# A change to a kernel

A Trainium2 kernel in raw Bass. Each change is traced through the code before it is run; then its result is given, and at the end why.

## The inputs

The reference program's inputs, by name, type and shape:

~~~text
x: float32 [1250, 1024]
src: int32 [20000]
dst: int32 [20000]
edge_weight: float32 [20000]
L0_gnn_qmask: float32 [50, 60, 2]
L0_gnn_W1: float32 [1024, 512]
L0_gnn_b1: float32 [512]
L0_gnn_gate_w: float32 [4, 1024, 1]
L0_gnn_gate_b: float32 [4, 1]
L1_gnn_bias: float32 [1024]
L2_gnn_W: float32 [1024, 1024]
L2_gnn_b: float32 [1024]
L3_gnn_W: float32 [1024, 1024]
L3_gnn_a: float32 [1, 2048]
~~~

## The kernel

This version passes the check below. Parts that the changes do not touch are left out, as marked.

~~~python
from contextlib import ExitStack
import concourse.bass as bass
from concourse import mybir
ALU = mybir.AluOpType
ACT = mybir.ActivationFunctionType
AX_X = mybir.AxisListType.X
F32 = mybir.dt.float32
F32R = mybir.dt.float32r
BF16 = mybir.dt.bfloat16
F16 = mybir.dt.float16
I32 = mybir.dt.int32
I16 = mybir.dt.int16
P = 128
D = 1024
HID = 512
# ... lines 16 to 18 left out
T = -(-N // P)
NP = T * P
KT = D // P
WT_TILES = KT
SPAN = 5
WINDOWS = N // SPAN
PER_GROUP = 10
CELL_GROUPS = WINDOWS // PER_GROUP
WEIGHT_GROUPS = -(-D // (PER_GROUP * SPAN))
# ... lines 28 to 32 left out
EDGE_ROWS = E // EP // EDGE_TILES
SPARE = WINDOWS * EP - E
# ... lines 35 to 40 stand in the diff
CHUNKS = 5
GENERAL_CHUNKS = E // (EP * CHUNKS)
HALF = NP // 2
HT = T // 2
BANK = 512
# ... lines 46 to 54 left out
WIDTHS = (BANK, BANK, N - 2 * BANK)
PASSES = [(f, c) for f in range(2) for c in (0, 2, 1)]
FIRST_HALF = len(WIDTHS)
PASS_TILES = BANK // P
# ... lines 59 to 65 stand in the diff
UNITS = ([("A11", t, B11) for t in range(PAIRS)] + [("A12", t, B21) for t in range(PAIRS)] + [("S2", t, T2) for t in range(PAIRS)]
         + [("S1", t, T1) for t in range(PAIRS)] + [("S4", t, B22) for t in range(PAIRS)]
         + [unit for n in range(PAIRS + 1) for unit in ([("S3", n, T3)] if n < PAIRS else []) + ([("A22", n - 1, T4)] if n > 0 else [])])
UNIT_OF = {(kind, t): n for n, (kind, t, _) in enumerate(UNITS)}
# ... lines 70 to 83 stand in the diff
EPS_LN = 1e-5
EPS_GAT = 1e-5
SLOPE = 0.1
LOGIT_FLOOR = -887.2
KIB = 1024
def build_program(nc, x, src, dst, edge_weight, w1, b1, gate_w, gate_b, bias1, w2, b2, w3_dram, att, out):
# ... lines 90 to 92 left out
    R_Y = base
    R_W = R_Y + 80 * KIB
    R_C = R_W + 64 * KIB
    R_X = R_C + T * NP * 2
# ... lines 97 to 108 left out
    def sem(name):
        return ctx.enter_context(nc.semaphore(name))
    def sems(name, n):
        return [sem(f"{name}{i}") for i in range(n)]
    ps = ctx.enter_context(nc.psum_tensor("ps", [P, 8 * BANK], F32))
# ... lines 114 to 118 left out
    wt_dram = nc.dram_tensor("weight_rows", (NP, D), F32).ap()
    xin = [at(f"xin{b}", [P, D], F32, R_X + b * 4 * KIB) for b in range(2)]
    xres = [at(f"xres{b}", [P, D], F32, R_X + (8 + 4 * b) * KIB) for b in range(2)]
# ... lines 122 to 126 left out
    wt_raw = at("wt_raw", [P, KT, D], F32, R_W + 32 * KIB)
# ... lines 128 to 158 left out
    second_sum = at("second_sum", [P, PAIRS, HID], F32, R_C)
# ... lines 160 to 180 left out
    countT = at("countT", [P, T, NP], I16, R_C)
    count = at("count", [P, T, NP], I16, R_C)
    def packed(place):
        o = [place]
        def build(name, shape, dtype):
            size = 4 if dtype in (F32, F32R, I32) else 2
            for n in shape[1:]:
                size *= n
            offset = o[0]
            o[0] += -(-size // 32) * 32
            assert o[0] <= R_C, name
            return at(name, shape, dtype, offset)
        return build
    build = packed(R_W)
# ... lines 195 to 206 stand in the diff
    src_rows = prep("src_rows", [P, EDGE_TILES, EP], I32)
    ew_rows = prep("ew_rows", [P, EDGE_TILES, EP], F32)
# ... lines 209 to 239 left out
    count_row = [at(f"count_row{b}", [P, NP], I16, R_Y + (71 + 5 * b) * KIB) for b in range(2)]
    weight_row = [at(f"weight_row{b}", [P, D], F32, R_X + (8 + 4 * b) * KIB) for b in range(2)]
    ident = small("ident", [P, P], F32)
# ... lines 243 to 253 left out
    scale = small("scale", [P, 2], F32)
# ... lines 255 to 276 left out
    row_all = small("row_all", [P, D], F32)
# ... lines 278 to 280 left out
    consts_done = sem("consts_done")
# ... lines 282 to 294 left out
    product_read = sems("product_read", 2)
    w_landed = sems("w_landed", 4)
# ... lines 297 to 302 left out
    res_landed = sems("res_landed", 2)
    res_added = sem("res_added")
    stored = sems("stored", 2)
    class Dense:
        def __init__(self, n, norm, load):
            self.n = n
            self.norm = norm
            self.load = load
        def pairs(self, i):
            return HT * self.n + i
        def norm_pairs(self, i):
# ... lines 314 to 320 stand in the diff
    dst_chain = sem("dst_chain")
# ... lines 322 to 332 left out
    cells_ready = sem("cells_ready")
# ... lines 334 to 342 stand in the diff
    weights_stored = sems("weights_stored", 2)
# ... lines 344 to 356 left out
    gen_stored = sem("gen_stored")
# ... lines 358 to 374 left out
    half_stored = sems("half_stored", HT)
# ... lines 376 to 383 left out
    sums_read = sem("sums_read")
    w2_chain = sem("w2_chain")
# ... lines 386 to 391 stand in the diff
    unit_read = sem("unit_read")
# ... lines 393 to 432 left out
    PRODUCTS = [ps[:, (2 + 2 * b) * BANK:(4 + 2 * b) * BANK] for b in range(2)]
    PRODUCT = [None, PRODUCTS, PRODUCTS[::-1]]
    UNIT_BANK = [ps[:, n * BANK:(n + 1) * BANK] for n in BANK_OF]
    PRODUCT0 = [ps[:, (5 - b) * BANK:(6 - b) * BANK] for b in range(2)]
    COUNTS = ps[:, 0:NP]
# ... lines 438 to 445 stand in the diff
    BLOCKS = [(0, BANK), (BANK, 2 * BANK), (2 * BANK, NP)]
    SUMS = [ps[:, k * BANK:(k + 1) * BANK] for k in range(HT)]
    U_ALL = ps[:, HT * BANK:HT * BANK + HALF]
    PASS_BANKS = [[ps[:, n * BANK:(n + 2) * BANK] for n in pair] for pair in ((0, 6), (2, 4))]
# ... lines 450 to 452 left out
    W_RAW = [None, [wt_raw[:, k, :] for k in range(KT)], [w3_raw[k // (KT // 2)][:, k % (KT // 2), :] for k in range(KT)]]
    W_HI = [None, [wt_hi[:, k, :] for k in range(KT)], [w3[:, k, 0, :] for k in range(KT)]]
    W_LO = [None, [wt_lo[:, k, :] for k in range(KT)], [w3[:, k, 1, :] for k in range(KT)]]
# ... lines 456 to 461 stand in the diff
        g = PER_STEP * (t - FIRST_STEP) + place + lead
        return [g] if 0 <= g < CELL_GROUPS else []
    def tiles_behind(t, place, behind):
        g = PER_STEP * (t - FIRST_STEP) + place - behind
        return [a for a in range(T) if last_group(a) == g]
    def split_act(act, d, ks):
        for k in ks:
            if k % 2 == 0:
                act.wait_ge(w_landed[k // 2], 16 * d.load)
            nc.scalar.activation(W_HI[d.n][k], W_RAW[d.n][k], ACT.Copy).then_inc(w_hi_ready, 1)
    def split_dve(dve, d, ks):
        for k in ks:
            dve.wait_ge(w_hi_ready, KT * d.n + k + 1)
            nc.vector.tensor_tensor(W_LO[d.n][k], W_RAW[d.n][k], W_HI[d.n][k].bitcast(F32),
                                    ALU.subtract).then_inc(w_lo_ready, 1)
    def stats_dve(dve, d, i, b):
        t = 2 * i + b
        dve.wait_ge(xin_landed[b], 16 * d.norm_pairs(i + 1))
        for half in range(2):
            nc.vector.bn_stats(stats[b][:, half, :], xin[b][:, half * 512:(half + 1) * 512]).then_inc(ln_chain, 1)
        settled(dve, ln_chain, LN_STEPS * d.tiles(t) + 2)
        nc.vector.bn_aggr(mv[:, b, :], stats[b][:, :, :].rearrange("p a s -> p (a s)")).then_inc(ln_chain, 1)
        dve.wait_ge(ln_chain, LN_STEPS * d.tiles(t) + 3)
        nc.vector.tensor_scalar(shift[:, b:b + 1], mv[:, b, 0:1], -1.0, None, ALU.mult).then_inc(shift_ready, 1)
    def variance_dve(dve, d, i):
        nc.vector.tensor_scalar(variance[:, :], mv[:, :, 1], EPS_LN, None, ALU.add).then_inc(var_ready, 1)
# ... lines 488 to 516 left out
    def h_act(act, d, i, b):
        act.wait_ge(shift_ready, d.tiles(2 * i + b + 1))
        nc.scalar.activation(xin[b][:, :], xin[b][:, :], ACT.Relu, bias=shift[:, b:b + 1]).then_inc(h_ready, 1)
    def transposed_act(act, d, i, b):
        t = 2 * i + b
        act.wait_ge(h_transposed[b], d.norm_pairs(i + 1))
        nc.scalar.activation(hT_hi[b][:, :, :].rearrange("p k m -> p (k m)"), TRANSPOSED,
                             ACT.Copy).then_inc(hT_hi_ready, 1)
# ... lines 525 to 601 left out
    def sums_block(kind, t):
        tile = t if kind in ("A11", "A12", "S2", "S4") else PAIRS + t
        half = 1 if kind in ("A12", "S4", "A22") else 0
        return sums[:, tile, QK * half:QK * half + QK, :]
    def unit_sum(n):
        kind, t, _ = UNITS[n]
        if kind == "A12":
            return top_left[t % len(top_left)][:, :]
        if kind == "S4":
            return top_right[t][:, :]
# ... lines 612 to 622 stand in the diff
    @block.sync
    def _(sp):
# ... lines 625 to 630 stand in the diff
        sp.dma_start(b1_all[:, :], b1.partition_broadcast(P)).then_inc(bias_landed, 16)
        load_edges(ew_rows, edge_weight, ew_landed)
        for q in range(4):
            sp.dma_start(w1_raw[:, 2 * q:2 * q + 2, :], w1[2 * q * P:(2 * q + 2) * P, :].rearrange("(k p) n -> p k n", p=P)
                         ).then_inc(w_landed[q], 16)
        sp.dma_start(gb[:, :], gate_b.rearrange("k a -> (k a)").partition_broadcast(P)).then_inc(consts_landed, 16)
        sp.dma_start(gw[:, :], gate_w[0].rearrange("c a -> (c a)").partition_broadcast(P)).then_inc(gw_landed, 16)
        for t in range(2, T):
            n = min(P, N - t * P)
# ... lines 640 to 647 stand in the diff
            sp.sem_inc(gen_stored, 1)
            with sp.Fori(0, T) as a:
                with sp.Fori(0, GENERAL_CHUNKS) as c:
                    settled(sp, gen_used, a * GENERAL_CHUNKS + c + 1)
                    for to, of in ((ends_raw[0:EP, 0, :], src), (ends_raw[0:EP, 1, :], dst), (gen_ew[0:EP, :], edge_weight)):
                        sp.dma_start(to, of[bass.ds(c * (EP * CHUNKS), EP * CHUNKS)].rearrange("(p c) -> p c", c=CHUNKS)
# ... lines 654 to 661 stand in the diff
        for b in range(2):
            sp.wait_ge(product_ready[b], HT)
# ... lines 664 to 670 stand in the diff
                         ).then_inc(gw_landed, 16)
        d = dense[1]
        def load_x1(i):
            for b in range(2):
# ... lines 675 to 677 left out
                sp.dma_start(xin[b][:, :], x1_dram[rows(2 * i + b), :]).then_inc(xin_landed[b], 16)
# ... lines 679 to 688 left out
        for q, (to, half, cols) in enumerate(((b11, 0, 0), (b12, 0, 1), (b22, 1, 1), (b21, 1, 0))):
            sp.dma_start(to[:, :, :], w2[half * HID:(half + 1) * HID, cols * HID:(cols + 1) * HID].rearrange("(k p) n -> p k n", p=P)
                         ).then_inc(w_landed[q], 16)
# ... lines 692 to 697 left out
        d = dense[2]
        def load_w3(part):
            for q in (2 * part, 2 * part + 1):
# ... lines 701 to 708 stand in the diff
                if t < PAIRS:
# ... lines 710 to 713 left out
                sp.dma_start(xin[b][:, :], x3_dram[rows(t), :]).then_inc(xin_landed[b], 16)
        def load_count(i):
# ... lines 716 to 721 stand in the diff
            load_x3(i)
# ... lines 723 to 725 left out
        def load3(i, b):
            if i > 0:
                sp.wait_ge(gat_landed[b], 16 * i)
            sp.dma_start(res3[i % 2][b][:, :], x3_dram[rows(2 * i + b), :]).then_inc(gat_landed[b], 16)
# ... lines 730 to 749 left out
    def _(pool):
# ... lines 751 to 753 left out
        nc.gpsimd.affine_select(out=ident[:, :], in_=ones[:, :], pattern=[[-1, P]], compare_op=ALU.is_equal, fill=0.0,
                                base=0, channel_multiplier=1).then_inc(consts_done, 1)
        nc.gpsimd.memset(ones_b[:, :], 1.0).then_inc(consts_done, 1)
# ... lines 757 to 762 left out
                       allow_small_or_imprecise_dtypes=True).then_inc(firsts_done, 1)
# ... lines 764 to 771 stand in the diff
        scale_pool(pool, 0)
# ... lines 773 to 778 left out
        nc.gpsimd.tensor_tensor(left_over[0], ew_whole, part[0], ALU.subtract).then_inc(parts_chain, 1)
# ... lines 780 to 785 left out
        for a in range(T):
# ... lines 787 to 790 left out
            if a < WT_TILES:
                pool.wait_ge(weights_copied, a + 1)
                pool.dma_start(wt_dram[a * P:(a + 1) * P, :], weight_row[a % 2][:, :]).then_inc(weights_stored[a % 2], 16)
        pool.wait_ge(complete_ready, 1)
        whole = pool.value_load(complete[0:1, 0:1], min_val=0, max_val=1)
        with pool.If(whole == 0):
            for b in range(2):
                pool.wait_ge(count_stored[b], 16 * HT)
# ... lines 799 to 801 left out
            nc.gpsimd.tensor_copy(iota_h[:, :], iota_f[:, :]).then_inc(gen_consts, 1)
# ... lines 803 to 809 stand in the diff
            pool.wait_ge(product_read[t % 2], t // 2 + 1)
            pool.dma_start(x1_dram[t * P:(t + 1) * P, 0:HID], g[:, t, :], accum_op=ALU.add).then_inc(first_stored, 16)
        pool.wait_ge(first_stored, 16 * T)
        for n, t in enumerate([*range(HT), *(HT + dd for dd in LAST_SUMS)]):
            pool.wait_ge(sum_read, T * (GATES - 1) + n + 1)
            pool.dma_start(x1_dram[t * P:(t + 1) * P, HID:D], g[:, t, :], accum_op=ALU.add).then_inc(half_stored[t // 2], 16)
# ... lines 816 to 821 left out
        def store1(t):
            b = t % 2
            pool.wait_ge(product_read[b], d.pairs(t // 2 + 1))
            nc.gpsimd.tensor_tensor(xres[b][:, :], xres[b][:, :], row_all[:, :], ALU.add).then_inc(res_added, 1)
            pool.wait_ge(res_added, t + 1)
            pool.dma_start(x2_dram[rows(t), :], xres[b][:, :]).then_inc(stored[b], 16)
# ... lines 828 to 833 left out
        for t in range(T):
# ... lines 835 to 860 stand in the diff
            tile = t if kind in ("A12", "S4") else PAIRS + t
            half = 0 if kind in ("A12", "A22") else 1
# ... lines 863 to 877 stand in the diff
        pool.wait_ge(unit_done, len(UNITS))
        for b in range(2):
            pool.dma_start(att_all[b][:, :], att[0, b * D:(b + 1) * D].partition_broadcast(P)).then_inc(att_landed, 16)
# ... lines 881 to 899 left out
    def _(act):
        d = dense[0]
        def take_cells(g):
# ... lines 903 to 905 left out
            def moved(to, some, first, tiles):
                d0 = g * GROUP_NODES
                return nc.scalar.activation(
                    to[:, :, d0:d0 + GROUP_NODES].rearrange("p s (n w d) -> p n w s d", n=2, d=SPAN),
                    windows[:, :, :, first:first + tiles * SPAN].rearrange("p n w (s d) -> p n w s d", d=SPAN), ACT.Copy)
# ... lines 911 to 924 stand in the diff
            nc.scalar.activation(g[:, t, :], PRODUCT0[t % 2], ACT.Identity,
                                 scale=scale0[:, t // 2, t % 2:t % 2 + 1]).then_inc(product_read[t % 2], 1)
        def place_bias(t):
# ... lines 928 to 931 left out
            elif t > 1:
                act.wait_ge(product_read[t % 2], t // 2)
            act.wait_ge(scale_ready, t // 2 + 1)
            nc.scalar.activation(PRODUCT0[t % 2], b1_all[:, :], ACT.Identity,
                                 scale=bias_scale[:, t // 2, t % 2:t % 2 + 1]).then_inc(bias_placed, 1)
# ... lines 937 to 947 stand in the diff
        for k in range(KT):
            if k == 2:
                place_bias(0)
            if k % 2 == 0:
                act.wait_ge(w_landed[k // 2], 16)
            nc.scalar.activation(w1_hi[:, k, :], w1_raw[:, k, :], ACT.Copy).then_inc(w_hi_ready, 1)
        act.wait_ge(ends_picked, 2)
        for n in range(2):
            nc.scalar.activation(edges[0:EP, n, :], PICKED[n][0:EP, 1, :], ACT.Copy).then_inc(picked_copied, 1)
# ... lines 957 to 1005 left out
        with act.If(whole == 0):
            act.wait_ge(count_row_ready, T)
            for b in range(2):
                act.wait_ge(weights_stored[b], 16 * WT_TILES // 2)
            act.sem_inc(gen_copied, 1)
# ... lines 1011 to 1027 stand in the diff
        nc.scalar.activation(rden[:, 0, 0:1], zeros[:, 0:1], ACT.Tanh).then_inc(settles, 1)
        def g_split(t):
            nc.scalar.activation(g_hi[:, t, :], g[:, t, :], ACT.Identity,
                                 scale=dis[:, 0, t:t + 1]).then_inc(g_hi_ready, 1)
# ... lines 1032 to 1044 left out
        def half_act(q, r, h, split, last=False):
# ... lines 1046 to 1097 left out
        def hs_relu(t):
            act.wait_ge(hs_minus_ready, t + 1)
            nc.scalar.activation(hs_f[:, :, t, 1, :], xres[t % 2][:, :].rearrange("p (h n) -> p h n", n=HID), ACT.Relu,
                                 bias=hs_minus[:, t % 2:t % 2 + 1]).then_inc(hs_h_ready, 1)
# ... lines 1102 to 1104 left out
        def hs_hi_of(t):
            act.wait_ge(hs_h_ready, t + 1)
            act.wait_ge(hs_scale_ready, t // 2 + 1)
            nc.scalar.activation(hs[:, :, t, 0, :], hs_f[:, :, t, 1, :], ACT.Identity,
                                 scale=hs_scale[:, t % 2:t % 2 + 1]).then_inc(hs_hi_ready, 1)
# ... lines 1110 to 1134 left out
        def part_hi_of(n):
            kind, t, _ = UNITS[n]
# ... lines 1137 to 1150 left out
        def relu_of(n):
            act.wait_ge(unit_read, n + 1)
            nc.scalar.activation(unit_sum(n), unit_sum(n), ACT.Relu).then_inc(relu_done, 1)
# ... lines 1154 to 1178 left out
        for n in range(T * len(PASSES)):
# ... lines 1180 to 1190 left out
                w2_hi_of(*early[n])
            if n == T * (len(PASSES) - 1):
# ... lines 1193 to 1211 stand in the diff
            act.wait_ge(product_ready[b], d.pairs(i + 1))
            act.wait_ge(scale_ready, d.norm_pairs(i) + 1)
            nc.scalar.activation(y_all[:, bass.ds(t, 1), 0, :].rearrange("p a n -> p (a n)"), PRODUCT[d.n][b], ACT.Identity,
                                 scale=scale[:, b:b + 1]).then_inc(y_hi_ready, 1)
        def exps(grp, s):
            act.wait_ge(leaky_ready, T * grp + s + 1)
            nc.scalar.activation(att_e[s][:, :], att_e[s][:, :], ACT.Exp, scale=-1.0, bias=ar_minus[:, s:s + 1]).then_inc(exp_ready, 1)
        def positive(grp, s):
# ... lines 1220 to 1225 left out
            nc.scalar.activation(att_e[s][:, :], al_all[:, bass.ds(grp * GC, GC)], ACT.Relu, scale=(1.0 - SLOPE) / SLOPE,
                                 bias=ar_rest[:, s:s + 1]).then_inc(logit_ready, 1)
# ... lines 1228 to 1236 left out
        def elu_act(m, j, cols=ALL):
            act.wait_ge(gat_neg_ready, m + 1)
            nc.scalar.activation(elu_neg[j][:, cols], elu_neg[j][:, cols], ACT.Exp).then_inc(gat_exp_ready, 1)
            nc.scalar.activation(gat_sums[j][:, cols], gat_sums[j][:, cols], ACT.Relu,
                                 scale=rden[:, j, 1:2]).then_inc(gat_pos_ready, 1)
# ... lines 1242 to 1280 left out
        for q in range(2):
            end = slice(HID + q * QUARTER, HID + (q + 1) * QUARTER)
            act.wait_ge(gat_ready, T + 1 + q)
            nc.scalar.activation(elu_neg[1][:, end], LAST_QUARTERS[q], ACT.Exp, scale=rden[:, 1, 1:2]).then_inc(gat_exp_ready, 1)
# ... lines 1285 to 1291 stand in the diff
            nc.vector.tensor_copy(row_last[0:EDGE_ROWS, :], dst_rows[0:EDGE_ROWS, :, EP - 1]).then_inc(dst_chain, 1)
# ... lines 1293 to 1330 left out
        def cells(g):
# ... lines 1332 to 1347 left out
            if g < WEIGHT_GROUPS:
                dve.wait_ge(cells_chain, g + 1)
                last = nc.vector.tensor_tensor(
                    right[k][0:EP, :, CELLS:CELLS + 3 * WCELLS].rearrange("p w (n a b) -> p w n a b", n=3, b=2),
                    right[k][0:EP, :, 0:WCELLS].rearrange("p w (a b) -> p w a b", b=2).unsqueeze(2).to_broadcast([EP, PER_GROUP, 3, WCELLS // 2, 2]),
# ... lines 1353 to 1368 stand in the diff
            if isinstance(count, int) and count < T:
                dve.wait_ge(product_read[t % 2], t // 2 + 1)
            nc.vector.tensor_tensor_reduce(gate_scratch[:, :], g[:, t, :], gw[:, 0:HID], 1.0, 0.0, ALU.mult, ALU.add,
# ... lines 1372 to 1498 left out
        def half_dve(q, h, nxt, last=False):
# ... lines 1500 to 1558 left out
        d1 = dense[1]
        def residual(t):
            b = t % 2
# ... lines 1562 to 1569 stand in the diff
            hs_steps[0] += 1
        def hs_stats_of(t):
# ... lines 1572 to 1578 left out
            nc.vector.tensor_scalar(hs_minus[:, b:b + 1], hs_mv[:, b, 0:1], -1.0, None, ALU.mult).then_inc(hs_minus_ready, 1)
# ... lines 1580 to 1647 left out
        def w2_lo_of(n, j):
            dve.wait_ge(w2_hi_ready, 2 * n + j + 1)
            nc.vector.tensor_tensor(w2_piece(W2_LO, n, j), w2_piece(W2_RAW, n, j), w2_piece(W2_HI, n, j).bitcast(F32), ALU.subtract
                                    ).then_inc(w2_lo_ready, 1)
# ... lines 1652 to 1655 left out
        def part_lo_of(n):
            kind, t, _ = UNITS[n]
# ... lines 1658 to 1663 stand in the diff
            if kind == "A11":
                other = row_all[:, 0:HID]
            elif kind in ("A12", "S2", "S1", "A22"):
# ... lines 1667 to 1673 stand in the diff
            if kind == "A12" and t >= len(top_left):
                dve.wait_ge(half_stored[t - len(top_left)], 48)
            if kind == "S4" and t == 0:
                dve.wait_ge(w2_lo_ready, 2 * B22 + 2)
            if kind == "S4" and t == PAIRS - 1:
                dve.wait_ge(half_stored[0], 48)
                dve.wait_ge(half_stored[PAIRS - 1], 48)
            nc.vector.tensor_tensor(unit_sum(n), UNIT_BANK[n], other, ALU.add).then_inc(unit_read, 1)
        dve.wait_ge(loops_added, T)
        for p in range(len(PASSES)):
# ... lines 1684 to 1702 left out
            if p == len(PASSES) - 1:
                part_lo_of(1)
# ... lines 1705 to 1728 stand in the diff
            t = 2 * i + b
# ... lines 1730 to 1817 left out
        nc.vector.tensor_scalar(res[:, end], res[:, end], 1.0, None, ALU.subtract).then_inc(elu_added, 1)
        dve.wait_ge(elu_added, T + 1)
        for q in range(2):
            end = slice(HID + q * QUARTER, HID + (q + 1) * QUARTER)
            dve.wait_ge(gat_exp_ready, T + 1 + q)
            nc.vector.scalar_tensor_tensor(elu_neg[1][:, end], elu_neg[1][:, end], 1.0, res[:, end], ALU.min, ALU.add).then_inc(gat_chain, 1)
            dve.wait_ge(gat_chain, GAT_STEPS * T + 1 + q)
            dve.wait_ge(gat_pos_ready, T + 1 + q)
# ... lines 1826 to 1832 stand in the diff
            for t in range(EDGE_TILES):
# ... lines 1834 to 1855 left out
        def cells_pe(g):
# ... lines 1857 to 1862 left out
            for i in range(PER_GROUP):
# ... lines 1864 to 1872 left out
                else:
# ... lines 1874 to 1900 stand in the diff
            for dd in range(HT):
                last = nc.tensor.matmul(U_ALL[:, dd * P:(dd + 1) * P], u[:, h * HT + dd:h * HT + dd + 1].to_broadcast([P, P]), ident[:, :],
# ... lines 1903 to 2051 left out
        def unit_pe(n):
            kind, t, w = UNITS[n]
            pe.wait_ge(part_lo_ready, n + 1)
# ... lines 2055 to 2058 left out
            elif BANK_OF[n] in (2, 3, 4, 5):
                pe.wait_ge(sums_read, 2 * len(PASSES))
            else:
# ... lines 2062 to 2068 stand in the diff
                        last = nc.tensor.matmul(UNIT_BANK[n], left, right[:, k, :],
                                                start=(kind != "A22" and k == 0 and len(rights) == 2 and right is W2_HI[w]),
                                                stop=(k == QK - 1 and len(rights) == 1), skip_group_check=True)
            last.then_inc(unit_done, 1)
# ... lines 2073 to 2153 left out
~~~

## The check

Each version is built for the chip and then run in the instruction-level simulator with its race detector on. The run must end, and the outputs must be finite and agree with the reference within bounds. A version can fail by a data race, a semaphore race, a deadlock, NaN or inf, wrong values, a read of memory that it has not written, or a refusal by the build. The simulator fills memory that was never written with NaN and refuses most reads of bytes that still belong to an earlier tile.

## Change 1, to the kernel above

~~~diff
--- before.py
+++ after.py
@@ -35,6 +35,7 @@
 RING = 3
 HALF_GROUP = PER_GROUP // 2
 FIRST_STEP = 2
+TURN_LAG = 3
 LATE_TILE = FIRST_STEP + 2
 PER_STEP = 4
 LEAD = 2
@@ -59,7 +60,7 @@
 COUNT_RING = 4
 PAIRS = T // 2
 QK = KT // 2
-W2_LOAD = 3
+W2_LOAD = 10
 BLOCK_RING = 6
 BLOCK_LEAD = 3
 B11, B21, T2, T1, B22, T3, T4 = range(7)
@@ -70,14 +71,18 @@
 UNIT_BANKS = (0, 1, 6, 7, 0, 1, 6, 7, 0, 1, 2, 3, 4, 5, 2, 3, 4, 5, 2, 3, 0, 1, 4, 5, 0)
 LATE_BANKS = (1, 2, 3, 0, 1)
 BANK_OF = [LATE_BANKS[t] if kind in ("S3", "A22") else UNIT_BANKS[n] for n, (kind, t, _) in enumerate(UNITS)]
-ADDS = [("bias", 0)] + [(kind, t) for kind in ("S1", "S2", "S4") for t in range(PAIRS)] + [(kind, t) for t in range(PAIRS) for kind in ("S3", "biased")]
+ADDS = [(kind, t) for t in range(PAIRS) for kind in ("S1", "S2")] + [(kind, t) for kind in ("S4", "S3") for t in range(PAIRS)]
 ADD_OF = {add: n for n, add in enumerate(ADDS)}
 SPLIT_AT = {0: (T2, 0), 1: (T2, 1), 3: (T1, 0), 4: (T1, 1), 6: (B22, 0), 7: (B22, 1), 11: (T3, 0), 12: (T3, 1), 16: (T4, 0), 17: (T4, 1)}
 RELU_UNITS = [n for n, (kind, _, _) in enumerate(UNITS) if kind in ("A12", "S4", "S3", "A22")]
-W3_AT = {25: 0, 26: 1, 27: 2, 28: 3, 30: 4, 31: 5, 33: 6, 34: 7}
+W3_AT = {23: 0, 24: 1, 25: 2, 26: 3, 30: 4, 31: 5, 32: 6, 33: 7}
+TRANSPOSE_UNIT = 32
 W3_FREE = [(0, 0, 2 * T3 + 2), (0, 0, 2 * T1 + 2), (0, 0, 2 * T4 + 2), (22, ADD_OF["S3", 1] + 1, 0), (24, ADD_OF["S3", 3] + 1, 0),
            (28, len(ADDS), 0), (32, len(ADDS), 0), (35, len(ADDS), 0)]
 EARLY = 3
+SQUARE = 32
+QUARTERS = P // SQUARE
+GEN_STORES = 16 * (1 + QUARTERS)
 TAIL = 3
 LN_STEPS = 3
 NORM_STEPS = 4
@@ -195,12 +200,10 @@
     weights_sd = build("weights_sd", [P, KT, WEIGHT_GROUPS * GROUP_NODES], F32)
     left = [build(f"left{k}", [P, PER_GROUP, P], BF16) for k in range(RING)]
     right = [build(f"right{k}", [P, PER_GROUP, CELLS + 3 * WCELLS], BF16) for k in range(RING)]
-    count_b = [build(f"count_b{b}", [P, T, P], BF16) for b in range(2)]
     row_ids = build("row_ids", [P, WINDOWS, 2], BF16)
     cell_ids = build("cell_ids", [P, WINDOWS, 2], BF16)
     ew_ids = build("ew_ids", [P, WINDOWS, 3, 2], BF16)
     iota_b = build("iota_b", [P, P], BF16)
-    ident_b = build("ident_b", [P, P], BF16)
     b1_all = build("b1_all", [P, HID], F32)
     prep = packed(R_W)
     dst_rows = prep("dst_rows", [P, EDGE_TILES, EP], I32)
@@ -314,7 +317,7 @@
             return HT * self.norm + i
         def tiles(self, t):
             return T * self.norm + t
-    dense = [Dense(0, 0, 1), Dense(1, 1, 2), Dense(2, 2, 4)]
+    dense = [Dense(0, 0, 1), Dense(1, 1, 1 + 2 * QUARTERS), Dense(2, 2, W2_LOAD + 1)]
     dst_landed = sem("dst_landed")
     src_landed = sem("src_landed")
     ew_landed = sem("ew_landed")
@@ -334,9 +337,7 @@
     cells_used = sem("cells_used")
     counts_copied = sem("counts_copied")
     weights_taken = sem("weights_taken")
-    count_b_ready = sem("count_b_ready")
-    count_transposed = sem("count_transposed")
-    weights_transposed = sem("weights_transposed")
+    count_transposed = sems("count_transposed", 2)
     weights_copied = sem("weights_copied")
     count_row_ready = sem("count_row_ready")
     count_stored = sems("count_stored", 2)
@@ -386,6 +387,7 @@
     w2_hi_ready = sem("w2_hi_ready")
     w2_lo_ready = sem("w2_lo_ready")
     add_done = sem("add_done")
+    bias_added = sem("bias_added")
     part_hi_ready = sem("part_hi_ready")
     part_lo_ready = sem("part_lo_ready")
     unit_done = sem("unit_done")
@@ -438,8 +440,6 @@
     WEIGHTS = [ps[:, 3 * BANK:4 * BANK], ps[:, 7 * BANK:8 * BANK]]
     COUNT_T = COUNTS
     CELL_SUMS = ps[:, 0:2 * BANK].rearrange("p (n c) -> p n c", c=BANK)
-    ROWS = ps[:, 2 * BANK:4 * BANK]
-    COUNT_ROWS = ps[:, 2 * BANK:2 * BANK + NP // 2].bitcast(BF16)
     FIRST_ROWS = ps[:, 0:WINDOWS]
     PICKED = [ps[:, n * BANK:n * BANK + 2 * WINDOWS].rearrange("p (v w) -> p v w", w=WINDOWS) for n in (4, 1, 2, 3, 0)]
     MISSED = ps[:, 4 * BANK - 1:4 * BANK]
@@ -456,6 +456,10 @@
     W_PAIRS = [None, [wt_raw[:, 2 * q:2 * q + 2, :] for q in range(4)], [w3_raw[q // 2][:, q % 2 * 2:q % 2 * 2 + 2, :] for q in range(4)]]
     def rows(t):
         return bass.ds(t * P, P)
+    def by_quarter(row):
+        return row.rearrange("p (i s r) -> p s i r", i=QUARTERS, r=SQUARE)
+    def squares(rows_of, j):
+        return rows_of.rearrange("(i c) (j x) -> j c i x", c=SQUARE, j=QUARTERS)[j]
     def last_group(a):
         return -(-min((a + 1) * P, N) // GROUP_NODES) - 1
     def groups_at(t, place, lead):
@@ -612,11 +616,6 @@
         return second_sum[:, t, :] if kind in ("S1", "S3") else first_sum[:, t, :]
     def w2_piece(of, n, j):
         return of[n][:, 2 * j:2 * j + 2, :]
-    def load_weights(eng, d, dram):
-        for q in range(4):
-            eng.dma_start(W_PAIRS[d.n][q],
-                          dram[2 * q * P:(2 * q + 2) * P, :].rearrange("(k p) n -> p k n", p=P)
-                          ).then_inc(w_landed[q], 16)
     def settled(eng, semaphore, value):
         eng.wait_ge(semaphore, value)
         eng.sem_inc(settles, 1)
@@ -625,6 +624,11 @@
         sp.dma_start(xin[0][:, :], x[0:P, :]).then_inc(xin_landed[0], 16)
         def load_edges(to, of, landed):
             sp.dma_start(to[0:EDGE_ROWS, :, :], of.rearrange("(t p c) -> p t c", t=EDGE_TILES, c=EP)).then_inc(landed, 16)
+        def turn_counts(a):
+            sp.wait_ge(counts_copied, last_group(a) + 1)
+            sp.wait_ge(count_stored[a % 2], 16 * (a // 2))
+            for s in range(T):
+                sp.dma_start_transpose(count_row[a % 2][:, s * P:(s + 1) * P], countT[:, s, a * P:(a + 1) * P]).then_inc(count_transposed[a % 2], 16)
         load_edges(dst_rows, dst, dst_landed)
         sp.dma_start(xin[1][:, :], x[P:2 * P, :]).then_inc(xin_landed[1], 16)
         load_edges(src_rows, src, src_landed)
@@ -640,8 +644,15 @@
             sp.wait_ge(h_transposed[t % 2], t // 2)
             sp.dma_start(xin[t % 2][0:n, :], x[t * P:t * P + n, :]).then_inc(xin_landed[t % 2], 16)
             sp.dma_start(x1_dram[(t - 2) * P:(t - 1) * P, :], x[(t - 2) * P:(t - 1) * P, :]).then_inc(rows_stored, 16)
+            for place in range(PER_STEP):
+                for a in tiles_behind(t - TURN_LAG, place, 0):
+                    turn_counts(a)
         sp.dma_start(x1_dram[(T - 2) * P:N, :], x[(T - 2) * P:N, :]).then_inc(rows_stored, 16)
         sp.dma_start(x1_dram[N:NP, :], x[0:NP - N, :]).then_inc(rows_stored, 16)
+        for t in range(T - TURN_LAG, T):
+            for place in range(PER_STEP):
+                for a in tiles_behind(t, place, 0):
+                    turn_counts(a)
         sp.wait_ge(complete_ready, 1)
         whole = sp.value_load(complete[0:1, 0:1], min_val=0, max_val=1)
         with sp.If(whole == 0):
@@ -654,8 +665,10 @@
                                      ).then_inc(gen_landed, 16)
                 settled(sp, gen_row_ready, a + 1)
                 sp.dma_start(count_dram[rows(a), :], count_row[0][:, :]).then_inc(gen_stored, 16)
-                sp.dma_start(wt_dram[rows(a), :], weight_row[0][:, :]).then_inc(gen_stored, 16)
-                settled(sp, gen_stored, 32 * (a + 1) + 1)
+                for j in range(QUARTERS):
+                    sp.dma_start(squares(wt_dram[rows(a), :], j), weight_row[0][SQUARE * j:SQUARE * (j + 1), :].rearrange("c (i x) -> c i x", i=QUARTERS)
+                                 ).then_inc(gen_stored, 16)
+                settled(sp, gen_stored, GEN_STORES * (a + 1) + 1)
         for b in range(2):
             sp.wait_ge(weights_stored[b], 16 * WT_TILES // 2)
             sp.wait_ge(count_stored[b], 16 * HT)
@@ -664,7 +677,11 @@
         sp.wait_ge(built, 3)
         sp.wait_ge(dis_ready, 1)
         sp.dma_start(dis_dram.rearrange("(t p) -> p t", p=P), dis[:, 1, :], allow_slow_non_contiguous=True).then_inc(consts_landed, 16)
-        load_weights(sp, dense[1], wt_dram)
+        for q in range(4):
+            for k in (2 * q, 2 * q + 1):
+                for j in range(QUARTERS):
+                    sp.dma_start(wt_raw[SQUARE * j:SQUARE * (j + 1), k, :].rearrange("c (i x) -> c i x", i=QUARTERS),
+                                 squares(wt_dram[k * P:(k + 1) * P, :], j)).then_inc(w_landed[q], 16)
         with sp.Fori(0, GATES - 1) as r:
             settled(sp, gates_ready, T * (r + 1))
             sp.dma_start(gw[:, :], gate_w[bass.ds(r + 1, 1)].rearrange("k c a -> (k c a)").partition_broadcast(P)
@@ -701,8 +718,6 @@
                 sp.dma_start(W_PAIRS[2][q], w3_dram[2 * q * P:(2 * q + 2) * P, :].rearrange("(k p) n -> p k n", p=P)).then_inc(w_landed[q], 16)
         sp.wait_ge(unit_done, UNIT_OF["S1", PAIRS - 1] + 1)
         load_w3(0)
-        sp.wait_ge(unit_done, UNIT_OF["S4", PAIRS - 1] + 1)
-        load_w3(1)
         def load_x3(i):
             for b in range(2):
                 t = 2 * i + b
@@ -716,6 +731,8 @@
             sp.dma_start(count[:, bass.ds(2 * i, 2), :], count_dram[bass.ds(2 * i * P, 2 * P), :].rearrange("(t p) s -> p t s", p=P)
                          ).then_inc(count_landed, 16)
         load_x3(0)
+        sp.wait_ge(unit_done, UNIT_OF["S4", PAIRS - 1] + 1)
+        load_w3(1)
         load_x3(1)
         sp.wait_ge(w_lo_ready, KT * 3)
         for i in range(2, HT):
@@ -764,8 +781,6 @@
         nc.gpsimd.iota(iota_b[:, :], [[1, P]], base=0, channel_multiplier=0,
                        allow_small_or_imprecise_dtypes=True).then_inc(firsts_done, 1)
         nc.gpsimd.memset(countT[:, :, N:NP], 0).then_inc(firsts_done, 1)
-        pool.wait_ge(consts_done, 3)
-        nc.gpsimd.tensor_copy(ident_b[:, :], ident[:, :]).then_inc(consts_done, 1)
         pool.wait_ge(src_landed, 16)
         nc.gpsimd.tensor_copy(src_h[0:EDGE_ROWS, :, :], src_rows[0:EDGE_ROWS, :, :]).then_inc(src_ready, 1)
         pool.wait_ge(firsts_done, 1)
@@ -803,7 +818,7 @@
             with pool.Fori(0, T) as a:
                 settled(pool, gen_copied, 2 * (a + 1) + 1)
                 nc.gpsimd.tensor_copy(count_row[0][:, :], count_f[:, :]).then_inc(gen_row_ready, 1)
-            pool.wait_ge(gen_stored, 32 * T + 1)
+            pool.wait_ge(gen_stored, GEN_STORES * T + 1)
         pool.sem_inc(built, 1)
         pool.wait_ge(rows_stored, 16 * T)
         for t in range(T):
@@ -835,26 +850,10 @@
             store1(t)
             if t + 2 < T:
                 load1(t + 2)
-        def add_block(kind, t):
-            if kind == "S1":
-                if t == 0:
-                    pool.wait_ge(sums_read, 2 * len(PASSES))
-                nc.gpsimd.tensor_tensor(sums_block("S1", t), sums_block("S1", t), sums_block("A22", t), ALU.add).then_inc(add_done, 1)
-            elif kind == "S2":
-                pool.wait_ge(part_lo_ready, UNIT_OF["A11", t] + 1)
-                pool.wait_ge(add_done, ADD_OF["S1", t] + 1)
-                nc.gpsimd.tensor_tensor(sums_block("S2", t), sums_block("S1", t), sums_block("S2", t), ALU.subtract).then_inc(add_done, 1)
-            elif kind == "S4":
-                pool.wait_ge(part_lo_ready, UNIT_OF["A12", t] + 1)
-                pool.wait_ge(add_done, ADD_OF["S2", t] + 1)
-                nc.gpsimd.tensor_tensor(sums_block("S4", t), sums_block("S4", t), sums_block("S2", t), ALU.subtract).then_inc(add_done, 1)
-            else:
-                pool.wait_ge(part_lo_ready, UNIT_OF["S1", t] + 1)
-                nc.gpsimd.tensor_tensor(sums_block("S3", t), sums_block("A22", t), sums_block("S2", t), ALU.subtract).then_inc(add_done, 1)
         def bias_second(t):
             pool.wait_ge(unit_read, UNIT_OF["S1", t] + 1)
-            pool.wait_ge(add_done, 1)
-            nc.gpsimd.tensor_tensor(second_sum[:, t, :], second_sum[:, t, :], row_all[:, HID:D], ALU.add).then_inc(add_done, 1)
+            pool.wait_ge(bias_added, 1)
+            nc.gpsimd.tensor_tensor(second_sum[:, t, :], second_sum[:, t, :], row_all[:, HID:D], ALU.add).then_inc(bias_added, 1)
         def add_unit(m):
             kind, t, _ = UNITS[RELU_UNITS[m]]
             pool.wait_ge(relu_done, m + 1)
@@ -863,15 +862,10 @@
             pool.dma_start(x3_dram[tile * P:(tile + 1) * P, half * HID:(half + 1) * HID], unit_sum(RELU_UNITS[m]), accum_op=ALU.add
                            ).then_inc(half_stored[t] if tile < PAIRS else bottom_added, 16)
         pool.wait_ge(bias_landed, 48)
-        nc.gpsimd.tensor_tensor(row_all[:, HID:D], row_all[:, HID:D], row_all[:, 0:HID], ALU.subtract).then_inc(add_done, 1)
-        for kind in ("S1", "S2"):
-            for t in range(PAIRS):
-                add_block(kind, t)
+        nc.gpsimd.tensor_tensor(row_all[:, HID:D], row_all[:, HID:D], row_all[:, 0:HID], ALU.subtract).then_inc(bias_added, 1)
         for t in range(PAIRS):
-            add_block("S4", t)
             add_unit(t)
         for t in range(PAIRS):
-            add_block("S3", t)
             bias_second(t)
         for m in range(PAIRS, len(RELU_UNITS)):
             add_unit(m)
@@ -911,14 +905,9 @@
             moved(countT, windows, 0, T).then_inc(counts_copied, 1)
             if g < WEIGHT_GROUPS:
                 moved(weights_sd, windows, CELLS, KT).then_inc(weights_taken, 1)
-        def take_weight_rows(a):
-            act.wait_ge(weights_transposed, a + 1)
-            act.wait_ge(weights_stored[a % 2], 16 * (a // 2))
-            nc.scalar.activation(weight_row[a % 2][:, :], ROWS, ACT.Copy).then_inc(weights_copied, 1)
-        def take_count_rows(a):
-            act.wait_ge(count_transposed, a + 1)
-            act.wait_ge(count_stored[a % 2], 16 * (a // 2))
-            nc.scalar.activation(count_row[a % 2][:, :], COUNT_ROWS, ACT.Copy,
+        def sum_count_rows(a):
+            act.wait_ge(count_transposed[a % 2], 16 * T * (a // 2 + 1))
+            nc.scalar.activation(count_row[a % 2][:, :], count_row[a % 2][:, :], ACT.Copy,
                                  accum_out=deg[:, a:a + 1]).then_inc(count_row_ready, 1)
         def take_x1(t):
             act.wait_ge(product_ready[t % 2], t // 2 + 1)
@@ -937,11 +926,8 @@
         def place_act(t, place):
             for n in groups_at(t, place, 0):
                 take_cells(n)
-            for a in tiles_behind(t, place, 1):
-                if a < WT_TILES:
-                    take_weight_rows(a)
-            for a in tiles_behind(t, place, 2):
-                take_count_rows(a)
+            for a in tiles_behind(t, place, 3):
+                sum_count_rows(a)
         h_act(act, d, 0, 0)
         transposed_act(act, d, 0, 0)
         h_act(act, d, 0, 1)
@@ -1011,17 +997,18 @@
             act.sem_inc(gen_countT_ready, 1)
             with act.Fori(0, T) as a:
                 act.wait_ge(gen_summed, a + 1)
-                act.wait_ge(gen_stored, 32 * a + 1)
+                act.wait_ge(gen_stored, GEN_STORES * a + 1)
                 nc.scalar.activation(count_f[:, :], COUNTS, ACT.Copy,
                                      accum_out=deg[:, bass.ds(a, 1)]).then_inc(gen_copied, 1)
                 for n in range(2):
-                    last = nc.scalar.activation(weight_row[0][:, n * BANK:(n + 1) * BANK], WEIGHTS[n], ACT.Copy)
+                    last = nc.scalar.activation(by_quarter(weight_row[0][:, :])[:, KT // 2 * n:KT // 2 * (n + 1), :, :],
+                                                WEIGHTS[n].rearrange("p (s i r) -> p s i r", i=QUARTERS, r=SQUARE), ACT.Copy)
                 last.then_inc(gen_copied, 1)
                 act.wait_ge(gen_transposed, a + 1)
                 nc.scalar.activation(countT[:, :, bass.ds(a * P, P)], COUNT_T.rearrange("p (s n) -> p s n", n=P),
                                      ACT.Copy).then_inc(gen_countT_ready, 1)
             act.wait_ge(gen_countT_ready, T + 1)
-            act.wait_ge(gen_stored, 32 * T + 1)
+            act.wait_ge(gen_stored, GEN_STORES * T + 1)
         act.sem_inc(built, 1)
         act.wait_ge(norm_chain, 2)
         nc.scalar.activation(norm_root[:, :, :], norm[:, :, :], ACT.Sqrt).then_inc(norm_root_ready, 1)
@@ -1193,19 +1180,20 @@
                 part_hi_of(0)
         for n in range(1, BLOCK_LEAD):
             part_hi_of(n)
-        for n in range(len(UNITS) + 1):
+        for n in range(len(UNITS) + 2):
             if n + BLOCK_LEAD < len(UNITS):
                 part_hi_of(n + BLOCK_LEAD)
+            if n == TRANSPOSE_UNIT + 1:
+                transposed_act(act, dense[2], 0, 0)
             if n in SPLIT_AT:
                 w2_hi_of(*SPLIT_AT[n])
-            if n - 1 in RELU_UNITS:
-                relu_of(n - 1)
             if n in W3_AT:
                 split3_act(W3_AT[n])
-            if n in (len(UNITS) - 4, len(UNITS) - 3):
-                h_act(act, dense[2], 0, n - (len(UNITS) - 4))
-            if n == len(UNITS) - 1:
-                transposed_act(act, dense[2], 0, 0)
+            if n - 2 in RELU_UNITS:
+                relu_of(n - 2)
+            if n in (TRANSPOSE_UNIT - 2, TRANSPOSE_UNIT - 1):
+                h_act(act, dense[2], 0, n - (TRANSPOSE_UNIT - 2))
+            if n == TRANSPOSE_UNIT:
                 root_act(act, dense[2], 0)
         def y_act(d, i, b):
             t = 2 * i + b
@@ -1285,7 +1273,7 @@
             nc.scalar.activation(gat_sums[1][:, end], LAST_QUARTERS[q], ACT.Relu, scale=rden[:, 1, 1:2]).then_inc(gat_pos_ready, 1)
     @block.vector
     def _(dve):
-        dve.wait_ge(consts_done, 5)
+        dve.wait_ge(consts_done, 4)
         d0 = dense[0]
         def rows_before():
             dve.wait_ge(dst_landed, 16)
@@ -1353,16 +1341,17 @@
                     ew_ids[0:EP, some, :, :].unsqueeze(3).to_broadcast([EP, PER_GROUP, 3, WCELLS // 2, 2]),
                     ALU.mult)
             last.then_inc(cells_ready, 1)
-        def count_rows_of(a):
-            dve.wait_ge(counts_copied, last_group(a) + 1)
-            if a >= 2:
-                dve.wait_ge(count_transposed, a - 1)
-            nc.vector.tensor_copy(count_b[a % 2][:, :, :], countT[:, :, a * P:(a + 1) * P]).then_inc(count_b_ready, 1)
+        def turn_weights(a):
+            dve.wait_ge(weights_taken, min(last_group(a) + 1, WEIGHT_GROUPS))
+            dve.wait_ge(weights_stored[a % 2], 16 * (a // 2))
+            nc.vector.transpose(weight_row[a % 2][:, :].rearrange("p (j s r) -> p j s r", j=QUARTERS, r=SQUARE),
+                                weights_sd[:, :, a * P:(a + 1) * P].rearrange("p s (j c) -> p j s c", c=SQUARE)).then_inc(weights_copied, 1)
         def place_dve(t, place):
             for n in groups_at(t, place, LEAD):
                 cells(n)
             for a in tiles_behind(t, place, 1):
-                count_rows_of(a)
+                if a < WT_TILES:
+                    turn_weights(a)
         def gates(t, count):
             if not isinstance(count, int) or count > 0:
                 dve.wait_ge(gates_ready, count)
@@ -1562,8 +1551,10 @@
             dve.wait_ge(res_landed[b], 16 * (t // 2 + 1))
             dve.wait_ge(product_ready[b], d1.pairs(t // 2 + 1))
             dve.wait_ge(scale_ready, d1.norm_pairs(t // 2) + 1)
-            nc.vector.scalar_tensor_tensor(xres[b][:, :], PRODUCT[1][b], scale[:, b:b + 1], xres[b][:, :],
-                                           ALU.mult, ALU.add).then_inc(product_read[b], 1)
+            for i in range(QUARTERS):
+                there = xres[b][:, :].rearrange("p (s i r) -> p i s r", i=QUARTERS, r=SQUARE)[:, i, :, :]
+                last = nc.vector.scalar_tensor_tensor(there, by_quarter(PRODUCT[1][b])[:, :, i, :], scale[:, b:b + 1], there, ALU.mult, ALU.add)
+            last.then_inc(product_read[b], 1)
         hs_steps = [0]
         def hs_step_done(instruction):
             instruction.then_inc(hs_chain, 1)
@@ -1658,6 +1649,22 @@
             of = parts[n % BLOCK_RING]
             dve.wait_ge(part_hi_ready, n + 1)
             nc.vector.tensor_tensor(of[:, 1, :, :], sums_block(kind, t), of[:, 0, :, :].bitcast(F32), ALU.subtract).then_inc(part_lo_ready, 1)
+        def add_block(kind, t):
+            if kind == "S1":
+                if t == 0:
+                    dve.wait_ge(sums_read, 2 * len(PASSES))
+                nc.vector.tensor_tensor(sums_block("S1", t), sums_block("S1", t), sums_block("A22", t), ALU.add).then_inc(add_done, 1)
+            elif kind == "S2":
+                dve.wait_ge(part_lo_ready, UNIT_OF["A11", t] + 1)
+                dve.wait_ge(add_done, ADD_OF["S1", t] + 1)
+                nc.vector.tensor_tensor(sums_block("S2", t), sums_block("S1", t), sums_block("S2", t), ALU.subtract).then_inc(add_done, 1)
+            elif kind == "S4":
+                dve.wait_ge(part_lo_ready, UNIT_OF["A12", t] + 1)
+                dve.wait_ge(add_done, ADD_OF["S2", t] + 1)
+                nc.vector.tensor_tensor(sums_block("S4", t), sums_block("S4", t), sums_block("S2", t), ALU.subtract).then_inc(add_done, 1)
+            else:
+                dve.wait_ge(part_lo_ready, UNIT_OF["S1", t] + 1)
+                nc.vector.tensor_tensor(sums_block("S3", t), sums_block("A22", t), sums_block("S2", t), ALU.subtract).then_inc(add_done, 1)
         def take_unit(n):
             kind, t, _ = UNITS[n]
             dve.wait_ge(unit_done, n + 1)
@@ -1667,7 +1674,7 @@
                 dve.wait_ge(unit_read, max(UNIT_OF[k, t] + 1 for k in ("A11", "A12", "S2") if UNIT_OF[k, t] < n))
                 other = first_sum[:, t, :]
             else:
-                dve.wait_ge(add_done, ADD_OF["biased", t] + 1)
+                dve.wait_ge(bias_added, t + 2)
                 if kind == "S3":
                     dve.wait_ge(unit_read, UNIT_OF["S4", t] + 1)
                 other = second_sum[:, t, :]
@@ -1705,24 +1712,31 @@
             take_pass(p, 1)
         part_lo_of(2)
         for n in range(len(UNITS) + 1):
-            if n + BLOCK_LEAD < len(UNITS):
-                part_lo_of(n + BLOCK_LEAD)
             if n == 1:
                 dve.wait_ge(bias_landed, 48)
             if n > 0:
                 take_unit(n - 1)
-            if n in SPLIT_AT:
-                w2_lo_of(*SPLIT_AT[n])
-            if n in W3_AT:
-                split_dve(dve, dense[2], [W3_AT[n]])
-            if n in (28, 29):
-                stats_dve(dve, dense[2], 0, n - 28)
-            if n == 29:
-                variance_dve(dve, dense[2], 0)
-            if n == len(UNITS) - 1:
+            if n + BLOCK_LEAD < len(UNITS):
+                part_lo_of(n + BLOCK_LEAD)
+            if n == TRANSPOSE_UNIT + 1:
                 for t in range(PAIRS - 1):
                     dve.wait_ge(half_stored[t], 64)
                 transposed_dve(dve, dense[2], 0, 0)
+            if 1 <= n <= PAIRS:
+                add_block("S1", n - 1)
+                add_block("S2", n - 1)
+            if 1 <= n - PAIRS <= PAIRS:
+                add_block("S4", n - PAIRS - 1)
+            if 13 <= n < 13 + PAIRS:
+                add_block("S3", n - 13)
+            if n in SPLIT_AT:
+                w2_lo_of(*SPLIT_AT[n])
+            if n - 1 in W3_AT:
+                split_dve(dve, dense[2], [W3_AT[n - 1]])
+            if n in (TRANSPOSE_UNIT - 4, TRANSPOSE_UNIT - 3):
+                stats_dve(dve, dense[2], 0, n - (TRANSPOSE_UNIT - 4))
+            if n == TRANSPOSE_UNIT - 3:
+                variance_dve(dve, dense[2], 0)
         scale_dve(dve, dense[2], 0)
         d3 = dense[2]
         def scores(i, b):
@@ -1826,7 +1840,7 @@
             nc.vector.tensor_tensor(res[:, end], elu_neg[1][:, end], gat_sums[1][:, end], ALU.add).then_inc(gat_added, 1)
     @block.tensor
     def _(pe):
-        pe.wait_ge(consts_done, 5)
+        pe.wait_ge(consts_done, 4)
         d0 = dense[0]
         def sum_rows_below():
             pe.wait_ge(dst_chain, 2 + EDGE_TILES)
@@ -1874,27 +1888,9 @@
                     last = nc.tensor.matmul(sums[:, at_col:at_col + CELLS], left[k][0:EP, i, :], right[k][0:EP, i, 0:CELLS],
                                             start=True, stop=True)
             last.then_inc(cells_used, 1)
-        def weight_rows_pe(a):
-            pe.wait_ge(weights_taken, min(last_group(a) + 1, WEIGHT_GROUPS))
-            pe.wait_ge(count_row_ready, a)
-            for s in range(KT):
-                last = nc.tensor.transpose(ROWS[:, s * P:(s + 1) * P], weights_sd[:, s, a * P:(a + 1) * P], ident[:, :])
-            last.then_inc(weights_transposed, 1)
-        def count_rows_pe(a):
-            pe.wait_ge(count_b_ready, a + 1)
-            pe.wait_ge(weights_copied, min(a + 1, WT_TILES))
-            pe.wait_ge(count_row_ready, a)
-            for s in range(T):
-                last = nc.tensor.transpose(COUNT_ROWS[:, s * P:(s + 1) * P], count_b[a % 2][:, s, :], ident_b[:, :])
-            last.then_inc(count_transposed, 1)
         def place_pe(t, place):
             for n in groups_at(t, place, 0):
                 cells_pe(n)
-            for a in tiles_behind(t, place, 1):
-                if a < WT_TILES:
-                    weight_rows_pe(a)
-            for a in tiles_behind(t, place, 2):
-                count_rows_pe(a)
         def spread_u(q, h):
             pe.wait_ge(u_ready, HT * q + HT)
             pe.wait_ge(tanh_ready, 2 * HT * q)
@@ -2062,7 +2058,7 @@
                 pe.wait_ge(sums_read, 2 * len(PASSES) - 2)
             of = parts[n % BLOCK_RING]
             for k in range(QK):
-                if k == QK // 2 and n == len(UNITS) - 1:
+                if k == QK // 2 and n == TRANSPOSE_UNIT:
                     transpose_pe(pe, dense[2], 0, 0)
                 for left, rights in ((of[:, 0, k, :], (W2_HI[w], W2_LO[w])), (of[:, 1, k, :], (W2_HI[w],))):
                     for right in rights:
~~~

### Trace

1. Hunks in order.
- Constants: `TURN_LAG = 3`, `W2_LOAD` 3→10, new `ADDS` order without "bias"/"biased", new `W3_AT`, `TRANSPOSE_UNIT = 32`, `QUARTERS = 4`, `GEN_STORES = 80`.
- `count_b`, `ident_b`, `ROWS`, `COUNT_ROWS`, `load_weights` removed.
- `dense` loads become 1, 9, 11. `count_transposed` becomes two DMA semaphores; `bias_added` is new.
- SP: `turn_counts` DMA-transposes `countT` into `count_row`; general-path store and `wt_raw` load go by `squares`; `load_w3(1)` moves behind `load_x3(0)`.
- Pool: `ident_b` copy gone (`consts_done` 5→4); `add_block` gone; bias adds use `bias_added`.
- ACT: `sum_count_rows` in place on `count_row`; general copy through `by_quarter`; unit loop reordered.
- DVE: `turn_weights` (32×32 transpose into `weight_row`), `residual` in four pieces, `add_block` moved here, unit loop reordered.
- PE: row transposes removed; `transpose_pe` moves to unit 32.

2. `w_landed` counts. The w1 load gives 16 per q. The new `wt_raw` load gives 2·4 DMAs per q, total 9·16, matching `1 + 2 * QUARTERS`. The w2 load makes 10, `load_w3` 11. `GEN_STORES`: one count store plus four weight stores, 16·5 = 80. `consts_done`: one increment removed, both waits lowered. All agree.

3. `turn_counts`, counts. Each call adds 16·T to `count_transposed[a % 2]`, and ACT waits `16 * T * (a // 2 + 1)`. Can call a+2 fill the count of call a? It waits `count_stored[a % 2] >= 16 * (a // 2)`, the store of row a; the pool lines ordering that store after `count_row_ready` are left out. The operands are I16, 128 partitions, SBUF destination, issued from SP only, so one transposing stream. The Trainium skill, DMA: Bandwidth & Descriptors, names bf16 and fp16 as the 2-byte transpose types on the ucode path; whether the builder takes I16 is not printed.

4. `turn_counts`, pad columns. T = 10 (UNITS: 7·PAIRS = 35 = the last `W3_FREE` entry), so NP = 1280. Call a = 9 reads `countT[:, s, 1152:1280]`, including `N:NP`, written by pool's memset under `firsts_done`. SP waits `counts_copied`, which follows `take_cells` on ACT, which follows PE cells and DVE cells; these use `iota_b`, also under `firsts_done`. Whether that wait value covers the memset lies in lines left out.

5. Deadlock through SP? In trip t, SP issues the `xin` load of t and then turns tiles of step t−3, which ACT produced in step t−3. ACT at step t, place p, waits for tile a with `last_group(a) = 4(t−2)+p−3`, a group of step t or t−1, whose transposes SP issues in trip t+3 or t+2. Trip t+3 first waits `h_transposed[(t+3) % 2] >= (t+3)//2`, the PE transpose of tile t+1, which needs ACT's `h_act` of tile t+1. Trip t+2 needs tile t. Group g with g%4 = 0 (lag 3 inside the same step) is the tight case. WINDOWS = N/5, groups of 50 nodes, `last_group(a) = ceil(128(a+1)/50) − 1`: 2, 5, 7, 10, 12, 15, 17, 20, 23, last. Cases 12, 20 and the last, 24, have g%4 = 0: ACT at step 5 place 3 needs SP trip 8, hence the PE transpose of tile 6. Whether `h_act` of tile 6 precedes step 5's places depends on the ACT step body, left out. The opening lines run `h_act(0,0)`, `transposed_act(0,0)`, `h_act(0,1)` ahead, so h leads the step by at least one tile, which fits.

6. `turn_weights`. It waits `weights_taken` and `weights_stored[a % 2]`, the waits of the two removed blocks, and increments `weights_copied` for pool. Layout: input p = 32m+r, element (j,s,c); output `weight_row[32m+c', (j,s,r')] = weights_sd[32m+r', s, aP+32j+c']`. The plain store gives `wt_dram[aP+32m+c', (j s r')]`. The load `squares(...)[j]` takes rows "(i c)" and columns "(j x)": `wt_raw[32j+c, k, (i, s, r)] = weights_sd[32i+r, s, kP+32j+c]`. Partition is node kP+32j+c; column (i,s,r) stands for true column sP+32i+r. `residual` views `xres` as "(s i r)" at i, shape [p,s,r], against `by_quarter(PRODUCT)[:, :, i, :]`, [p,s,r]. They match. The general path writes (i s r) by `by_quarter` and stores through the same `squares`, which inverts on load.

7. `residual` pieces touch disjoint columns; `product_read` rides on the last of four on a FIFO queue. One PSUM input each, legal.

8. Removed PE waits: `count_row_ready`, `weights_copied` guarded banks 2–3, which these stages no longer use. `weight_row` aliases `xres`; later `load1` waits are left out.

9. `add_block` on DVE. Indices: A11 0–4, A12 5–9, S2 10–14, S1 15–19, S4 20–24, S3 at 25, 26, 28, 30, 32, A22 at 27, 29, 31, 33, 34. S2(t) at n = t+1 needs `part_lo_ready >= t+1`, issued earlier. S4(t) at n = 6+t needs 6+t, done at n = 2+t. S3(t) at n = 13+t needs 16+t: `part_lo_of(n+3)` at n = 12+t is unit 15+t, value 16+t, issued. ACT `part_hi_of(10+t)` needs S2(t), issued at DVE n = t+1, ahead of `part_lo_of` at n = 7+t.
Does S1(t) write a block still in use? `sums_block("S1", t)` is tile 5+t, half 0, untouched by A11/A12. S3(t) writes that same block after `part_lo` of S1(t). It reads S2(t)'s block without an `add_done` wait: `part_lo_of(15+t)` follows `part_hi_of(15+t)` on ACT, after `part_hi_of(10+t)`, whose `add_done` wait is left out but must exist for its own read.
S1 at n = 1: the `sums_read` wait is on DVE's own `take_pass`, issued earlier.

10. `bias_added`. Pool: 1, then t+2 after `bias_second(t)`; DVE waits t+2. Matches. Pool runs `add_unit(0..4)` first, needing `relu_done` of unit 9 at ACT n = 11, well ahead of DVE's first need at unit 20. `take_unit` for A11 reads only `row_all[:, 0:HID]`.

11. Reordered loops. ACT n = 30, 31 `h_act` need DVE stats at n = 28, 29; these need `load_x3(0)`, now ahead of the S4 wait. PE unit 32 transposes after `h_ready`, which ACT gives at n = 30 after `relu_of(28)` (DVE n = 29). DVE n = 33 takes unit 32, waits `half_stored[0..3] >= 64` (S4 adds, early), then `hT_hi_ready` from ACT n = 33, issued before ACT's `split3_act(7)`.
`split3_act`: k = 6 at ACT n = 32, `W3_FREE` (32, …); k = 7 at n = 33 with (35, …). `W3_FREE` is not changed. Values 22, 24, 28, 32, 35 reach the unit count 35, a count of per-unit steps. If 35 is `part_lo_ready`, DVE gives it at n = 31, before anything from ACT n = 33. If it were `unit_done`, PE unit 34 needs the bank read of unit 31 only (DVE n = 32), and DVE n = 32 needs `split_dve(5)` from ACT n = 31; also no cycle. The old code had k = 7 at n = 34. The waiting line is left out.
`W3_FREE` k = 3 at ACT n = 26 needs `ADD_OF["S3",1]+1` = 17, issued at DVE n = 14. k = 0 at n = 23 needs `load_w3(0)` after unit 19. No cycle.

12. TRANSPOSED bank during unit 32: units 32, 33, 34 use `LATE_BANKS` 1, 0, 1; unit 28 bank 3, 29 bank 3... A22 t=1 takes bank 2 and S3 t=2 (unit 28) bank 3, A22 t=2 (unit 31) bank 3. The definition of TRANSPOSED is left out; `PRODUCTS` take banks 2–5. If it sat on banks 0–1 the old placement in unit 34 (bank 1) would have collided, so it lies elsewhere; `LATE_BANKS` avoids 4–7.

13. Forecast. No printed line shows a fault. The riskiest new access is the DMA transpose into `count_row`, closed by `sp.wait_ge(count_stored[a % 2], 16 * (a // 2))` and ACT's full-count wait. Residual risks are a refusal of the I16 transpose or the 4-D DVE transpose, then the tight lag of step 5. A pass is expected.

Verdict before the run: it passes the check (chance of passing: 57 in 100).

### Result

The version passed the check. It also gave the right result on a Trainium2 chip.

## Why change 1 passed

A near version failed with a semaphore race:

~~~text
SemaphoreRace: Activation (I-1269) waits for semaphore $155 count_transposed >= 160, which can be met by SP (I-296) (incremented it to 16), SP (I-297) (incremented it to 32), SP (I-298) (incremented it to 48), SP (I-299) (incremented it to 64), SP (I-300) (incremented it to 80), SP (I-301) (incremented it to 96), SP (I-302) (incremented it to 112), SP (I-303) (incremented it to 128), SP (I-304) (incremented it to 144), SP (I-305) (incremented it to 160) and also by SP (I-297) (incremented it to 32), SP (I-298) (incremented it to 48), SP (I-299) (incremented it to 64), SP (I-300) (incremented it to 80), SP (I-301) (incremented it to 96), SP (I-302) (incremented it to 112), SP (I-303) (increme [cut]
~~~

From that version to this one:

~~~diff
--- before.py
+++ after.py
@@ -338,5 +338,5 @@
     counts_copied = sem("counts_copied")
     weights_taken = sem("weights_taken")
-    count_transposed = sem("count_transposed")
+    count_transposed = sems("count_transposed", 2)
     weights_copied = sem("weights_copied")
     count_row_ready = sem("count_row_ready")
@@ -629,5 +629,5 @@
             sp.wait_ge(count_stored[a % 2], 16 * (a // 2))
             for s in range(T):
-                sp.dma_start_transpose(count_row[a % 2][:, s * P:(s + 1) * P], countT[:, s, a * P:(a + 1) * P]).then_inc(count_transposed, 16)
+                sp.dma_start_transpose(count_row[a % 2][:, s * P:(s + 1) * P], countT[:, s, a * P:(a + 1) * P]).then_inc(count_transposed[a % 2], 16)
         load_edges(dst_rows, dst, dst_landed)
         sp.dma_start(xin[1][:, :], x[P:2 * P, :]).then_inc(xin_landed[1], 16)
@@ -907,5 +907,5 @@
                 moved(weights_sd, windows, CELLS, KT).then_inc(weights_taken, 1)
         def sum_count_rows(a):
-            act.wait_ge(count_transposed, 16 * T * (a + 1))
+            act.wait_ge(count_transposed[a % 2], 16 * T * (a // 2 + 1))
             nc.scalar.activation(count_row[a % 2][:, :], count_row[a % 2][:, :], ACT.Copy,
                                  accum_out=deg[:, a:a + 1]).then_inc(count_row_ready, 1)
~~~

The weakest place is the new DMA transpose into the two-slot `count_row`. Each `turn_counts(a)` issues T = 10 transposes, so one row is worth 16·10 = 160.

In the near version all rows shared one `count_transposed`. Call 1 writes the other slot, and its wait `count_stored[a % 2] >= 16 * (a // 2)` is 0, so its transposes could be in flight beside those of call 0. The message shows this: ACT's wait for 160 can be met by I-296 to I-305, and also by a set that starts at I-297. The message is cut there. A set without I-296 holds only nine transposes of call 0, so its tenth increment must come from a later call, and call 1 is the next.

The rule comes from the Trainium skill, DMA: Bandwidth & Descriptors. DMAs in flight on one semaphore can fill each other's count, so each in-flight slot needs its own. On a chip, `sum_count_rows` could read part of a row stale (not run).

Here `sems("count_transposed", 2)` gives each slot its own count, and ACT waits `16 * T * (a // 2 + 1)`. The next call on the same semaphore is a+2, held by `sp.wait_ge(count_stored[a % 2], 16 * (a // 2))` until row a is stored. The pool lines that place that store behind ACT's read are left out; the clean race check is consistent with them.

The trace in hindsight. Step 3 decided it, asking whether call a+2 can fill call a's count and pointing to the `count_stored` wait, whose pool side is left out. It did not state why the semaphore must be per slot.

Step 5 holds: "Group g with g%4 = 0 (lag 3 inside the same step) is the tight case". A tile whose last group is g is turned in trip 5 + g//4, which for g of 20 or more means the lines after the loop. ACT waits in step 2 + (g+3)//4, which is trip−3 for g%4 = 0 and trip−2 otherwise, so the recount confirms it.

Two bank counts are false. Step 11 says unit 34 needs the bank read of unit 31, but unit 34 takes `LATE_BANKS[4]`, bank 1, last used by unit 32, while unit 31 is on bank 3. Step 12 first puts unit 29 on bank 3; it is A22 at t = 1 and takes bank 2, as the same step then says.

Steps 3, 4, 5, 8, 9, 11 and 12 rested on left-out lines; steps 5 and 12 closed on guesses. The result settles the I16 transpose, the 4-D `nc.vector.transpose` and the lag of `TURN_LAG = 3`.

To carry over. When several DMAs fill a ring of buffers and a reader waits for their summed count, check that each slot has its own semaphore, or that each batch on a shared one is ordered after the earlier batch's increments or after the reader's wait for them. Also check that the next batch into a slot is held until the slot has been consumed.
